# Extra TensorE matmuls between the excess transpose and the fast/general branch

A Trainium2 kernel in raw Bass, reviewed for correctness before it was run.

## The reference

~~~python
import numpy as np
import jax
import jax.numpy as jnp
def _softmax(x, axis=-1):
    return jax.nn.softmax(x, axis=axis)
def _gelu(x):
    return jax.nn.gelu(x, approximate=True)
def _silu(x):
    return jax.nn.silu(x)
def _sigmoid(x):
    return jax.nn.sigmoid(x)
def _layernorm(x, axis=-1, eps=1e-05):
    m = jnp.mean(x, axis=axis, keepdims=True)
    v = jnp.var(x, axis=axis, keepdims=True)
    return (x - m) / jnp.sqrt(v + eps)
def _scatter_add(tgt, idx, src, axis=0):
    return tgt.at[idx].add(src)
def _segment_sum(src, seg, n):
    return jax.ops.segment_sum(src, seg, n)
kernel_name = 'mk_gnn_preln_d1_gnn_r8_cd0185'
def setup_inputs(seed: int=0):
    np.random.seed(seed)
    _w = jnp.asarray
    def _rec_inputs():
        import jax
        import jax.numpy as jnp
        _gk = jax.random.key(seed)
        x = -0.0003713 + 1 * jax.random.normal(jax.random.fold_in(_gk, 1), (12500, 128), jnp.float32)
        src = jax.random.randint(jax.random.fold_in(_gk, 2), (200000,), 0, 12500, jnp.int32)
        dst = jax.random.randint(jax.random.fold_in(_gk, 3), (200000,), 0, 12500, jnp.int32)
        _o = jnp.argsort(dst, stable=True)
        src = src[_o]
        dst = dst[_o]
        edge_attr_128 = 5.93493e-05 + 1.00006 * jax.random.normal(jax.random.fold_in(_gk, 11), (200000, 128), jnp.float32)
        return (x, src, dst, edge_attr_128)
    x, src, dst, edge_attr_128 = _rec_inputs()
    def _L0_gnn_setup():
        import jax, jax.numpy as jnp
        import numpy as np
        N_NODES = 12500
        N_EDGES = 75000
        D_NODE = 128
        D_EDGE = 128
        HIDDEN = 128
        LN_EPS = 1e-05
        key = jax.random.key(seed)
        ks = jax.random.split(key, 12)
        x = jax.random.normal(ks[0], (N_NODES, D_NODE), dtype=jnp.float32)
        edge_index = jax.random.randint(ks[1], (2, N_EDGES), 0, N_NODES, dtype=jnp.int64)
        edge_attr = jax.random.normal(ks[2], (N_EDGES, D_EDGE), dtype=jnp.float32)
        in_dim = D_NODE + D_EDGE
        s1 = 1.0 / np.sqrt(in_dim)
        s2 = 1.0 / np.sqrt(HIDDEN)
        W1 = jax.random.uniform(ks[3], (in_dim, HIDDEN), minval=-s1, maxval=s1, dtype=jnp.float32)
        b1 = jax.random.uniform(ks[4], (HIDDEN,), minval=-s1, maxval=s1, dtype=jnp.float32)
        W2 = jax.random.uniform(ks[5], (HIDDEN, HIDDEN), minval=-s2, maxval=s2, dtype=jnp.float32)
        b2 = jax.random.uniform(ks[6], (HIDDEN,), minval=-s2, maxval=s2, dtype=jnp.float32)
        W3 = jax.random.uniform(ks[7], (HIDDEN, D_NODE), minval=-s2, maxval=s2, dtype=jnp.float32)
        b3 = jax.random.uniform(ks[8], (D_NODE,), minval=-s2, maxval=s2, dtype=jnp.float32)
        ln_w = jnp.ones((D_NODE,), dtype=jnp.float32)
        ln_b = jnp.zeros((D_NODE,), dtype=jnp.float32)
        return {'x': x, 'edge_index': edge_index, 'edge_attr': edge_attr, 'W1': W1, 'b1': b1, 'W2': W2, 'b2': b2, 'W3': W3, 'b3': b3, 'ln_w': ln_w, 'ln_b': ln_b}
    _L0_gnn_all = _L0_gnn_setup()
    _L0_gnn_in = {k: v for k, v in _L0_gnn_all.items() if k in ('W1', 'b1', 'W2', 'b2', 'W3', 'b3', 'ln_w', 'ln_b')}
    del _L0_gnn_all
    return {'x': x, 'src': src, 'dst': dst, 'edge_attr_128': edge_attr_128, 'L0_gnn_W1': _L0_gnn_in['W1'], 'L0_gnn_b1': _L0_gnn_in['b1'], 'L0_gnn_W2': _L0_gnn_in['W2'], 'L0_gnn_b2': _L0_gnn_in['b2'], 'L0_gnn_W3': _L0_gnn_in['W3'], 'L0_gnn_b3': _L0_gnn_in['b3'], 'L0_gnn_ln_w': _L0_gnn_in['ln_w'], 'L0_gnn_ln_b': _L0_gnn_in['ln_b']}
def reference(x, src, dst, edge_attr_128, L0_gnn_W1, L0_gnn_b1, L0_gnn_W2, L0_gnn_b2, L0_gnn_W3, L0_gnn_b3, L0_gnn_ln_w, L0_gnn_ln_b):
    import jax
    import jax.numpy as jnp
    def _L0_gnn_ref(x, edge_index, edge_attr, W1, b1, W2, b2, W3, b3, ln_w, ln_b):
        import jax, jax.numpy as jnp
        import numpy as np
        N_NODES = 12500
        N_EDGES = 75000
        D_NODE = 128
        D_EDGE = 128
        HIDDEN = 128
        LN_EPS = 1e-05
        col = edge_index[1]
        agg = jax.ops.segment_sum(edge_attr, col, num_segments=x.shape[0])
        h = jnp.concatenate([x, agg], axis=-1)
        h = jax.nn.relu(h @ W1 + b1)
        h = jax.nn.relu(h @ W2 + b2)
        h = h @ W3 + b3
        mu = jnp.mean(h, axis=-1, keepdims=True)
        var = jnp.mean(jnp.square(h - mu), axis=-1, keepdims=True)
        h = (h - mu) * jax.lax.rsqrt(var + LN_EPS) * ln_w + ln_b
        return h
    edge_index = jnp.stack([src, dst])
    h = jnp.maximum(_layernorm(x, axis=-1), 0.0)
    x = x + _L0_gnn_ref(h, edge_index, edge_attr_128, L0_gnn_W1, L0_gnn_b1, L0_gnn_W2, L0_gnn_b2, L0_gnn_W3, L0_gnn_b3, L0_gnn_ln_w, L0_gnn_ln_b)
    return x
_drawn_inputs = setup_inputs
def setup_inputs(seed=0):
    import zlib
    import numpy as np
    out = dict(_drawn_inputs(seed))
    spreads = {'L0_gnn_ln_w': (1.0, 0.2), 'L0_gnn_ln_b': (0.0, 0.1)}
    factors = {'L0_gnn_b1': 3.368}
    for name, (base, spread) in spreads.items():
        noise = np.random.default_rng([zlib.crc32(name.encode()), seed]).standard_normal(out[name].shape)
        drawn = base * np.exp(spread * noise) if base else spread * noise
        out[name] = jnp.asarray(drawn.astype(out[name].dtype))
    for name, factor in factors.items():
        out[name] = (out[name] * factor).astype(out[name].dtype)
    return out
~~~

## The kernel before

This version passed the check below.

Parts that the change does not touch are left out, as marked.

~~~python
from contextlib import ExitStack
import numpy as np
import concourse.bass as bass
from concourse import mybir
F32 = mybir.dt.float32
I32 = mybir.dt.int32
ALU = mybir.AluOpType
ACT = mybir.ActivationFunctionType
AX = mybir.AxisListType
P = 128
NODES, EDGES, D = 12500, 200000, 128
EPS = 1e-5
PER = 3
CHUNK = P * PER
WIN = 32
QC = P // WIN
HALF = QC // 2
LANDED = 2 * 16
QUAD = QC * CHUNK
QUADS = EDGES // QUAD
CHUNKS = QUADS * QC
TAIL0 = EDGES - CHUNK
DONE = CHUNKS * CHUNK - TAIL0
OCT = 2 * QC
GROUPS = NODES // CHUNK
LAST = GROUPS
LAST0 = GROUPS * CHUNK
LAST_PER = 2
LAST_N = NODES - LAST0
LAST_P = LAST_N // LAST_PER
LAST_CUT = LAST_P // 16 * 16
LAST_PARTS = ((0, LAST_CUT), (LAST_CUT, LAST_P))
ROWT = -(-(CHUNKS + 1) // P)
LROW = CHUNKS - (ROWT - 1) * P
NCOL = ROWT * P
RING = 8
SLACK = 96
NODES_PER_CHUNK = 24
BANK = 512
WINDOWS = -(-NODES // BANK)
AGG = WINDOWS * BANK
BLOCK = 12
BLOCKS = EDGES // (P * BLOCK)
REST = EDGES - BLOCKS * P * BLOCK
RP = 64
RC = REST // RP
TRIPLES = BLOCKS * BLOCK // 3 + 2
XAHEAD = 3
AHEAD = 6
OUT_PARTS = ((0, 48), (48, 96), (96, P))
STEPS = GROUPS - 1
ROUNDS = (STEPS - 3) // 2
STORED_EARLY = 8
WTS = 6 * 16
def gnn_kernel(nc, x, dst, edges, w1, b1, w2, b2, w3, b3, lnw, lnb, out):
    assert GROUPS == 32 and QUADS == 4 * STEPS + AHEAD and LAST_P * LAST_PER == LAST_N and RC * RP == REST
    with ExitStack() as ctx:
        def sb(name, shape, dt=F32):
            return ctx.enter_context(nc.sbuf_tensor(name, shape, dt))
        def sem(name):
            return ctx.enter_context(nc.semaphore(name))
        ring = sb("ring", [P, RING, QC * PER * D])
        agg = sb("agg", [P, AGG])
        xs = sb("xs", [P, GROUPS * CHUNK + LAST_PER * D])
        dst_i = sb("dst_i", [P, ROWT, CHUNK], I32)
        local = sb("local", [P, ROWT * CHUNK])
        local3 = local[:, :].rearrange("p (t k) -> p t k", t=ROWT)
        local_t = sb("local_t", [P, PER, NCOL])
        onehot = sb("onehot", [P, 2, OCT, PER, WIN])
        part = sb("part", [P, 2, D])
        place = sb("place", [P, 2, P])
        iota = sb("iota", [P, BANK])
        ident = sb("ident", [P, P])
        pidx = sb("pidx", [P, 1])
        widx = sb("widx", [P, 1])
        least = sb("least", [P, ROWT])
        turn = sb("turn", [P, ROWT])
        span = sb("span", [P, ROWT])
        least_row = sb("least_row", [1, NCOL])
        base_i = sb("base_i", [1, 3 + QUADS + 1 + 2], I32)
        row_at = sb("row_at", [P, QUADS + 1])
        rows_at = sb("rows_at", [P, AHEAD])
        excess = sb("excess", [P, 5])
        excess1 = sb("excess1", [P, 1])
        worst = sb("worst", [1, 1])
        flag_i = sb("flag_i", [1, 1], I32)
        signs = sb("signs", [1, 2, P])
        eps = sb("eps", [P, 1])
        root = sb("root", [P, 1])
        w1x = sb("w1x", [P, P])
        w1a = sb("w1a", [P, P])
        w2s = sb("w2s", [P, P])
        w3s = sb("w3s", [P, P])
        b1s = sb("b1s", [P, 1])
        b2s = sb("b2s", [P, 1])
        vec_row = sb("vec_row", [1, 3, D])
        vecs = sb("vecs", [P, 3, D])
        b3s, lnws, lnbs = (vecs[:, k, :] for k in range(3))
        x_stats = sb("x_stats", [P, PER, 6])
        x_mv = sb("x_mv", [P, PER, 2])
        x_std = sb("x_std", [P, PER])
        x_rstd = sb("x_rstd", [P, PER])
        x_shift = sb("x_shift", [P, PER])
        h = sb("h", [P, PER, D])
        h_t = sb("h_t", [P, CHUNK])
        h_last_t = sb("h_last_t", [P, LAST_N])
        hid1 = sb("hid1", [P, CHUNK])
        hid2 = sb("hid2", [P, PER, P])
        y = sb("y", [P, PER, D])
        z = sb("z", [P, PER, D])
        y_stats = sb("y_stats", [P, PER, 6])
        y_mv = sb("y_mv", [P, PER, 2])
        y_std = sb("y_std", [P, PER])
        y_rstd = sb("y_rstd", [P, PER])
        y_last_rstd = sb("y_last_rstd", [P, LAST_PER])
        def bank(name):
            return ctx.enter_context(nc.psum_tensor(name, [P, BANK], F32))
        part_ps = [bank("part_ps0"), bank("part_ps1")]
        place_ps = [bank("place_ps0"), bank("place_ps1")]
        ht_ps, hid1_ps, hid2_ps, y_ps = bank("ht_ps"), bank("hid1_ps"), bank("hid2_ps"), bank("y_ps")
        y_last_ps = part_ps[1]
        dst_padded = sem("dst_padded")
        dst_loaded = sem("dst_loaded")
        x_loaded = [sem("x_loaded_even"), sem("x_loaded_odd")]
        last_x_loaded = sem("last_x_loaded")
        wts_loaded = sem("wts_loaded")
        vec_loaded = sem("vec_loaded")
        vec_spread = sem("vec_spread")
        vecs_ready = sem("vecs_ready")
        iotas_ready = sem("iotas_ready")
        widx_ready = sem("widx_ready")
        eps_ready = sem("eps_ready")
        ident_ready = sem("ident_ready")
        agg_zeroed = sem("agg_zeroed")
        least_ready = sem("least_ready")
        local_ready = sem("local_ready")
        span_ready = sem("span_ready")
        least_t_done = sem("least_t_done")
        least_row_ready = sem("least_row_ready")
        local_t_done = sem("local_t_done")
        local_t_ready = sem("local_t_ready")
        tail_masked = sem("tail_masked")
        base_ready = sem("base_ready")
        row_at_done = sem("row_at_done")
        row_at_ready = sem("row_at_ready")
        excess_ready = sem("excess_ready")
        excess_t_done = sem("excess_t_done")
        worst_ready = sem("worst_ready")
        flag_ready = sem("flag_ready")
        edges_loaded = [sem(f"edges_loaded{k}") for k in range(RING)]
        onehot_ready = sem("onehot_ready")
        seg_done = sem("seg_done")
        part_copied = sem("part_copied")
        rows_ready = sem("rows_ready")
        place_ready = sem("place_ready")
        placed = sem("placed")
        added = sem("added")
        dve_went_on = sem("dve_went_on")
        pool_went_on = sem("pool_went_on")
        dst2_loaded = sem("dst2_loaded")
        dst2_ready = sem("dst2_ready")
        block_loaded = [sem("block_loaded0"), sem("block_loaded1")]
        rest_loaded = sem("rest_loaded")
        block_done = sem("block_done")
        dense_ready = sem("dense_ready")
        dense_used = sem("dense_used")
        zeros_ready = sem("zeros_ready")
        window_done = sem("window_done")
        window_free = sem("window_free")
        x_stats_done = sem("x_stats_done")
        x_mv_ready = sem("x_mv_ready")
        x_std_ready = sem("x_std_ready")
        x_rstd_done = sem("x_rstd_done")
        x_shift_ready = sem("x_shift_ready")
        h_ready = sem("h_ready")
        h_transposed = sem("h_transposed")
        ht_ready = sem("ht_ready")
        x_biased = sem("x_biased")
        hid1_done = sem("hid1_done")
        hid1_ready = sem("hid1_ready")
        hid2_done = sem("hid2_done")
        hid2_ready = sem("hid2_ready")
        y_done = sem("y_done")
        y_evacuated = sem("y_evacuated")
        y_stats_done = sem("y_stats_done")
        y_mv_ready = sem("y_mv_ready")
        y_std_ready = sem("y_std_ready")
        y_rstd_done = sem("y_rstd_done")
        y_centered = sem("y_centered")
        out_ready = sem("out_ready")
        z_scaled = sem("z_scaled")
        full_out_ready = sem("full_out_ready")
        stored = sem("stored")
        def half_of_edges(q, k):
            return edges[bass.ds(q * QUAD + k * (QUAD // 2), QUAD // 2), :].rearrange("(s p j) f -> p s (j f)", p=P, j=PER)
# ... lines 196 to 218 left out
        with nc.Block() as block:
            @block.sync
            def _(sp):
# ... lines 222 to 269 left out
                    def step(i, par, pairs, g=None, parts=()):
                        load_x(i + XAHEAD, (par + XAHEAD) % 2, pairs + (par + XAHEAD) // 2)
                        for k in range(4):
                            reload(4 * i + RING + AHEAD + k, (4 * par + AHEAD + k) % RING)
                            if k in parts:
                                store_part(g, parts[k])
                    step(0, 0, 0)
                    with sp.Fori(0, ROUNDS - STORED_EARLY) as t:
                        step(2 * t + 1, 1, t)
                        step(2 * t + 2, 0, t + 1)
                    with sp.Fori(ROUNDS - STORED_EARLY, ROUNDS) as t:
                        g = t - (ROUNDS - STORED_EARLY)
                        step(2 * t + 1, 1, t, g, {0: 0, 3: 1})
                        step(2 * t + 2, 0, t + 1, g, {2: 2})
                    sp.wait_ge(seg_done, QUADS - RING + 1)
                    tail = QUADS % RING
                    sp.dma_start(ring[:, tail, 0:PER * D],
                                 edges[TAIL0:EDGES, :].rearrange("(p j) f -> p (j f)", j=PER)).then_inc(edges_loaded[tail], 16)
                    pairs = (GROUPS - 2 - STORED_EARLY) // 2
                    for k in range(pairs):
                        store_two(STORED_EARLY + 2 * k)
                    for g in range(STORED_EARLY + 2 * pairs, GROUPS - 1):
                        store(g)
                    store_last(GROUPS)
                    singles = GROUPS - STORED_EARLY - 2 * pairs
                    sp.wait_ge(stored, 16 * (len(OUT_PARTS) * STORED_EARLY + pairs + singles + len(LAST_PARTS)))
                def general():
                    d2 = dst_i[:, :, :].rearrange("p t k -> p (t k)")
                    sp.dma_start(d2[:, 0:BLOCKS * BLOCK].rearrange("p (b c) -> p b c", c=BLOCK),
                                 dst[0:BLOCKS * P * BLOCK].rearrange("(b p c) -> p b c", p=P, c=BLOCK)
                                 ).then_inc(dst2_loaded, 16)
                    sp.dma_start(d2[0:RP, BLOCKS * BLOCK:BLOCKS * BLOCK + RC],
                                 dst[EDGES - REST:EDGES].rearrange("(p c) -> p c", c=RC)).then_inc(dst2_loaded, 16)
                    for k in range(RING):
                        sp.wait_ge(edges_loaded[k], LANDED)
                    sp.dma_start(ring[0:RP, 4, 0:RC * D],
                                 edges[EDGES - REST:EDGES, :].rearrange("(p c) f -> p (c f)", c=RC)).then_inc(rest_loaded, 16)
                    with sp.Fori(0, WINDOWS) as w:
                        with sp.Fori(0, BLOCKS // 2) as b:
                            for par in range(2):
                                sp.wait_ge(block_done, w * BLOCKS + 2 * b + par + 1)
                                sp.dma_start(ring[:, par, :],
                                             edges[bass.ds((2 * b + par) * P * BLOCK, P * BLOCK), :]
                                             .rearrange("(p c) f -> p (c f)", c=BLOCK)).then_inc(block_loaded[par], 16)
                    load_x(XAHEAD, XAHEAD % 2, XAHEAD // 2)
                    with sp.Fori(2, GROUPS // 2) as t:
                        load_x(2 * t, 0, t)
                        load_x(2 * t + 1, 1, t)
                    with sp.Fori(0, GROUPS) as g:
                        store(g)
                    store_last(GROUPS + 1)
                    sp.wait_ge(stored, 16 * (GROUPS + len(LAST_PARTS)))
                branch(sp, fast, general)
            @block.tensor
            def _(pe):
                pe.wait_ge(ident_ready, 1)
                pe.wait_ge(vec_loaded, 3 * 16)
                nc.tensor.matmul(y_ps[:, 0:3 * D], signs[0:1, 0, :], vec_row[0:1, :, :].rearrange("o k f -> o (k f)"),
                                 start=True, stop=True).then_inc(vec_spread, 1)
                pe.wait_ge(least_ready, 1)
                for t in range(ROWT):
                    row = part_ps[t // 4][0:1, (t % 4) * P:(t % 4 + 1) * P]
                    last = nc.tensor.matmul(row, least[:, t:t + 1], ident[:, :], start=True, stop=True)
                last.then_inc(least_t_done, 1)
                pe.wait_ge(local_ready, 1)
                banks = [ht_ps, hid1_ps, hid2_ps]
                for t in range(ROWT):
                    if t >= len(banks):
                        pe.wait_ge(local_t_ready, t - len(banks) + 1)
                    for j in range(PER):
                        last = nc.tensor.transpose(banks[t % 3][:, j * P:(j + 1) * P], local3[:, t, j::PER], ident[:, :])
                    last.then_inc(local_t_done, 1)
                pe.wait_ge(least_row_ready, 1)
                for s in range(QC):
                    o = place_ps[0][s * WIN:(s + 1) * WIN, 0:QUADS + 1]
                    nc.tensor.matmul(o, signs[0:1, 0, 0:WIN], least_row[0:1, s:s + 4 * QUADS + 1:QC], start=True, stop=False)
                    last = nc.tensor.matmul(o, signs[0:1, 1, 0:WIN], least_row[0:1, 0:4 * QUADS + 1:QC], start=False, stop=True)
                last.then_inc(row_at_done, 1)
                def seg(q, par_q, load_count, oct_ready=None):
                    slot = par_q % RING
                    pe.wait_ge(edges_loaded[slot], load_count)
                    if oct_ready is not None:
                        pe.wait_ge(onehot_ready, oct_ready)
                    e = ring_slot(slot)
                    oct_par, first = (par_q // 2) % 2, (par_q % 2) * QC
                    for j in range(PER):
                        for s in range(QC):
                            last = nc.tensor.matmul(part_ps[par_q % 2][s * WIN:(s + 1) * WIN, 0:D],
                                                    onehot[:, oct_par, first + s, j, :],
                                                    e[:, s, j * D:(j + 1) * D], start=(j == 0), stop=(j == PER - 1))
                    last.then_inc(seg_done, 1)
                def put(q, par_q, rows=P, free=True):
                    pe.wait_ge(part_copied, q + 1)
                    pe.wait_ge(place_ready, q + 1)
                    if free:
                        pe.wait_ge(added, q - 1)
                    nc.tensor.matmul(place_ps[par_q % 2][:, 0:P], part[0:rows, par_q % 2, :], place[0:rows, par_q % 2, :],
                                     start=True, stop=True).then_inc(placed, 1)
                def transpose_h(g):
                    rows, per = shape(g)
                    pe.wait_ge(h_ready, nth(g))
                    if rows == P:
                        pe.wait_ge(ht_ready, nth(g) - 1)
                    for j in range(per):
                        last = nc.tensor.transpose(ht_ps[:, j * rows:(j + 1) * rows], h[0:rows, j, :], ident[0:rows, 0:rows])
                    last.then_inc(h_transposed, 1)
                def layer1_x(g):
                    n = shape(g)[0] * shape(g)[1]
                    pe.wait_ge(ht_ready, nth(g))
                    t = h_t if n == CHUNK else h_last_t
                    nc.tensor.matmul(hid1_ps[:, 0:n], w1x[:, :], t[:, :], start=True, stop=False)
                def layer1_sums(g, sums=None):
                    n = shape(g)[0] * shape(g)[1]
                    if sums is not None:
                        pe.wait_ge(added, sums)
                    nc.tensor.matmul(hid1_ps[:, 0:n], w1a[:, :], agg[:, bass.ds(g * CHUNK, n)],
                                     start=False, stop=True).then_inc(hid1_done, 1)
                def layer1(g, sums=None):
                    layer1_x(g)
                    layer1_sums(g, sums)
                def layer2(g):
                    n = shape(g)[0] * shape(g)[1]
                    pe.wait_ge(hid1_ready, g + 1)
                    nc.tensor.matmul(hid2_ps[:, 0:n], w2s[:, :], hid1[:, 0:n], start=True, stop=True).then_inc(hid2_done, 1)
                def layer3(g):
                    pe.wait_ge(hid2_ready, g + 1)
                    pe.wait_ge(y_evacuated, g + 1)
                    for j in range(PER):
                        last = nc.tensor.matmul(y_ps[:, j * D:(j + 1) * D], hid2[:, j, :], w3s[:, :], start=True, stop=True)
                    last.then_inc(y_done, 1)
                def layer3_last_bias():
                    nc.tensor.matmul(y_last_ps[0:LAST_P, 0:LAST_PER * D].rearrange("p (j f) -> p j f", j=LAST_PER),
                                     signs[0:1, 0, 0:LAST_P],
                                     b3s[0:1, :].unsqueeze(1).to_broadcast([1, LAST_PER, D]), start=True, stop=False)
                def layer3_last():
                    pe.wait_ge(hid2_ready, LAST + 1)
                    for j in range(LAST_PER):
                        last = nc.tensor.matmul(y_last_ps[0:LAST_P, j * D:(j + 1) * D], hid2[:, j, 0:LAST_P], w3s[:, :],
                                                start=False, stop=j == LAST_PER - 1)
                    last.then_inc(y_done, 1)
                for q in range(2):
                    seg(q, q, LANDED, 1)
                transpose_h(LAST)
                pe.wait_ge(excess_ready, 1)
                nc.tensor.matmul(place_ps[1][0:1, 0:P], excess1[:, 0:1], ident[:, :], start=True, stop=True).then_inc(excess_t_done, 1)
                def fast():
                    pe.wait_ge(wts_loaded, WTS)
                    for q in range(AHEAD):
                        if q >= 2:
                            pe.wait_ge(part_copied, q - 1)
                            seg(q, q, LANDED, q // 2 + 1)
                        if q >= 1:
                            put(q - 1, q - 1, free=q >= 3)
                    transpose_h(0)
                    def step(i, par, pairs):
                        for k in range(4):
                            turn_q = 4 * par + AHEAD + k
                            q = 4 * i + AHEAD + k
                            seg(q, turn_q, LANDED * (pairs + turn_q // RING + 1),
                                2 * i + AHEAD // 2 + k // 2 + 1 if k % 2 == 0 else None)
                            put(q - 1, turn_q - 1)
                            if k == 0:
                                layer1(i, 4 * i + AHEAD - 1)
                            elif k == 1:
                                layer2(i)
                            elif k == 2:
                                layer3(i)
                            else:
                                transpose_h(i + 1)
                    with pe.Fori(0, (STEPS - 1) // 2) as t:
                        step(2 * t, 0, t)
                        step(2 * t + 1, 1, t)
                    q, g = QUADS - 4, GROUPS - 2
                    def loads_of(quad):
                        return LANDED * (quad // RING + 1)
                    layer1_x(g)
                    seg(q, q, loads_of(q), q // 2 + 1)
                    put(q - 1, q - 1)
                    layer1_sums(g, q - 1)
                    put(q, q)
                    transpose_h(g + 1)
                    seg(q + 1, q + 1, loads_of(q + 1))
                    layer2(g)
                    put(q + 1, q + 1)
                    layer1_x(g + 1)
                    seg(q + 2, q + 2, loads_of(q + 2), q // 2 + 2)
                    layer3(g)
                    put(q + 2, q + 2)
                    seg(q + 3, q + 3, loads_of(q + 3))
                    layer1_sums(g + 1, QUADS - 1)
                    put(q + 3, q + 3)
                    slot = QUADS % RING
                    pe.wait_ge(onehot_ready, QUADS // 2 + 1)
                    pe.wait_ge(edges_loaded[slot], loads_of(QUADS) - LANDED + 16)
                    for j in range(PER):
                        last = nc.tensor.matmul(part_ps[QUADS % 2][0:WIN, 0:D], onehot[:, (QUADS // 2) % 2, 0, j, :],
                                                ring[:, slot, j * D:(j + 1) * D], start=(j == 0), stop=(j == PER - 1))
                    last.then_inc(seg_done, 1)
                    layer2(g + 1)
                    layer1_x(LAST)
                    put(QUADS, QUADS, rows=WIN)
                    layer3_last_bias()
                    layer3(g + 1)
                    layer1_sums(LAST, QUADS + 1)
                    layer2(LAST)
                    layer3_last()
                def general():
                    pe.wait_ge(wts_loaded, WTS)
                    pe.wait_ge(zeros_ready, 1)
                    pe.wait_ge(rest_loaded, 16)
                    acc = part_ps[0]
                    def triple(lhs, n, par, count, stop=False):
                        pe.wait_ge(dense_ready, count)
                        for c in range(n):
                            rows = lhs(c).shape[0]
                            last = nc.tensor.matmul(acc[:, :], lhs(c), ring[0:rows, 2 + par, c * BANK:(c + 1) * BANK],
                                                    start=False, stop=stop and c == n - 1)
                        last.then_inc(dense_used, 1)
                        return last
                    with pe.Fori(0, WINDOWS) as w:
                        pe.wait_ge(window_free, w + 1)
                        nc.tensor.matmul(acc[:, :], place[:, 0, :], iota[:, :], start=True, stop=False)
                        with pe.Fori(0, BLOCKS // 2) as b:
                            for par in range(2):
                                pe.wait_ge(block_loaded[par], w * (8 * BLOCKS) + b * 16 + 16)
                                for k in range(BLOCK // 3):
                                    triple(lambda c: ring[:, par, (3 * k + c) * D:(3 * k + c + 1) * D], 3, k % 2,
                                           w * TRIPLES + b * (2 * BLOCK // 3) + par * (BLOCK // 3) + k + 1)
                                nc.tensor.matmul(place_ps[0][0:1, 0:1], ident[:, 0:1], ident[:, 0:1],
                                                 start=True, stop=True).then_inc(block_done, 1)
                        triple(lambda c: ring[0:RP, 4, c * D:(c + 1) * D], 3, 0, w * TRIPLES + TRIPLES - 1)
                        triple(lambda c: ring[0:RP, 4, (3 + c) * D:(4 + c) * D], RC - 3, 1, w * TRIPLES + TRIPLES, stop=True)
                        nc.tensor.matmul(place_ps[0][0:1, 0:1], ident[:, 0:1], ident[:, 0:1],
                                         start=True, stop=True).then_inc(window_done, 1)
                    pe.wait_ge(window_free, WINDOWS + 1)
                    with pe.Fori(0, GROUPS) as g:
                        transpose_h(g)
                        layer1(g)
                        layer2(g)
                        layer3(g)
                    layer1(LAST)
                    layer2(LAST)
                    layer3_last_bias()
                    layer3_last()
                branch(pe, fast, general)
            @block.scalar
            def _(act):
                for k, a in enumerate((b3, lnw, lnb)):
                    act.dma_start(vec_row[0:1, k, :], a.rearrange("(o f) -> o f", o=1)).then_inc(vec_loaded, 16)
                act.wait_ge(eps_ready, 1)
                nc.scalar.activation(root[:, :], eps[:, :], ACT.Sqrt)
                act.wait_ge(dst_loaded, 3 * 16)
                for t, a in ((w1x, w1[0:P, :]), (w1a, w1[P:2 * P, :]), (w2s, w2), (w3s, w3),
                             (b1s, b1.rearrange("(p o) -> p o", o=1)), (b2s, b2.rearrange("(p o) -> p o", o=1))):
                    act.dma_start(t[:, :], a).then_inc(wts_loaded, 16)
                act.wait_ge(vec_spread, 1)
                nc.scalar.activation(vecs[:, :, :], y_ps[:, 0:3 * D].rearrange("p (k f) -> p k f", k=3), ACT.Copy).then_inc(vecs_ready, 1)
                act.wait_ge(least_t_done, 1)
                nc.scalar.activation(least_row[0:1, 0:4 * P], part_ps[0][0:1, :], ACT.Copy)
                nc.scalar.activation(least_row[0:1, 4 * P:NCOL], part_ps[1][0:1, 0:NCOL - 4 * P], ACT.Copy).then_inc(least_row_ready, 1)
                banks = [ht_ps, hid1_ps, hid2_ps]
                for t in range(ROWT):
                    act.wait_ge(local_t_done, t + 1)
                    nc.scalar.activation(local_t[:, :, t * P:(t + 1) * P],
                                         banks[t % 3][:, 0:CHUNK].rearrange("p (j s) -> p j s", j=PER), ACT.Copy
                                         ).then_inc(local_t_ready, 1)
                def copy_part(q, par_q, rows=P):
                    act.wait_ge(seg_done, q + 1)
                    nc.scalar.activation(part[0:rows, par_q % 2, :], part_ps[par_q % 2][0:rows, 0:D], ACT.Copy
                                         ).then_inc(part_copied, 1)
                def x_sqrt(g):
                    rows, per = shape(g)
                    act.wait_ge(x_mv_ready, nth(g))
                    nc.scalar.activation(x_std[0:rows, 0:per], x_mv[0:rows, 0:per, 1], ACT.Sqrt, bias=eps[0:rows, 0:1]
                                         ).then_inc(x_std_ready, 1)
                def normalise(g):
                    rows, per = shape(g)
                    act.wait_ge(x_shift_ready, nth(g))
                    for j in range(per):
                        last = nc.scalar.activation(h[0:rows, j, :], xg(g, j), ACT.Relu, bias=x_shift[0:rows, j:j + 1],
                                                    scale=x_rstd[0:rows, j:j + 1])
                    last.then_inc(h_ready, 1)
                def copy_ht(g):
                    rows, per = shape(g)
                    act.wait_ge(h_transposed, nth(g))
                    t = h_t if rows == P else h_last_t
                    nc.scalar.activation(t[:, :].rearrange("f (p j) -> f j p", j=per),
                                         ht_ps[:, 0:rows * per].rearrange("f (j p) -> f j p", j=per), ACT.Copy
                                         ).then_inc(ht_ready, 1)
                def relu1(g):
                    n = shape(g)[0] * shape(g)[1]
# ... lines 561 to 575 left out
                def fast():
# ... lines 577 to 584 left out
                    def step(i, first=False, more_x=False):
# ... lines 586 to 597 left out
                        if more_x:
                            x_sqrt(i + 2)
                            normalise(i + 2)
                    step(0, first=True)
                    with act.Fori(1, STEPS - 2) as i:
                        step(i)
                    step(STEPS - 2, more_x=True)
                    q, g = QUADS - 4, GROUPS - 2
                    copy_part(q, q)
# ... lines 607 to 614 left out
                    y_sqrt(g)
                    copy_part(QUADS, QUADS, rows=WIN)
                    relu2(g + 1)
                    relu1(LAST)
# ... lines 619 to 641 left out
            def _(pool):
                kw = dict(allow_small_or_imprecise_dtypes=True)
                nc.gpsimd.iota(iota[:, :], [[1, BANK]], base=0, channel_multiplier=0, **kw)
                nc.gpsimd.iota(pidx[:, :], [[0, 1]], base=0, channel_multiplier=1, **kw)
# ... lines 646 to 649 left out
                def rows_of(q, n, made):
                    if made:
                        pool.wait_ge(place_ready, q)
                    nc.gpsimd.tensor_copy(rows_at[:, 0:n], row_at[:, bass.ds(q, n)]).then_inc(rows_ready, 1)
                def placement(q, par_q, k, count, free=True):
                    if k == 0:
                        pool.wait_ge(rows_ready, count)
# ... lines 657 to 669 left out
                def fast():
# ... lines 671 to 676 left out
                    def step(i):
                        rows_of(4 * i + AHEAD, 4, True)
                        for k in range(4):
                            placement(4 * i + AHEAD + k, k, k, i + 2)
                        bias_x(i + 1)
                    with pool.Fori(0, STEPS) as i:
                        step(i)
                    rows_of(QUADS, 1, True)
                    placement(QUADS, QUADS, 0, STEPS + 2)
                    g = GROUPS - 1
# ... lines 687 to 695 left out
            def _(dve):
# ... lines 697 to 713 left out
                def shift_x(g):
                    rows, per = shape(g)
                    dve.wait_ge(x_rstd_done, nth(g))
                    nc.vector.scalar_tensor_tensor(x_shift[0:rows, 0:per], x_mv[0:rows, 0:per, 0], -1.0, x_rstd[0:rows, 0:per],
                                                   ALU.mult, ALU.mult).then_inc(x_shift_ready, 1)
                def make_onehot(m, par, free=True):
                    if free:
                        dve.wait_ge(seg_done, 2 * m - 2)
                    nc.vector.tensor_tensor(
                        onehot[:, par % 2, :, :, :],
                        iota[:, 0:WIN].unsqueeze(1).unsqueeze(1).to_broadcast([P, OCT, PER, WIN]),
                        local_t[:, :, bass.ds(m * OCT, OCT)].rearrange("p j s -> p s j").unsqueeze(3).to_broadcast([P, OCT, PER, WIN]),
                        ALU.is_equal).then_inc(onehot_ready, 1)
                nc.vector.memset(dst_i[:, ROWT - 1, :], 0).then_inc(dst_padded, 1)
# ... lines 728 to 733 left out
                dve.wait_ge(iotas_ready, 1)
                nc.vector.tensor_scalar(ident[:, :], iota[:, 0:P], pidx[:, 0:1], None, ALU.is_equal).then_inc(ident_ready, 1)
                for s in range(QC):
                    rows = slice(s * WIN, (s + 1) * WIN)
                    last = nc.vector.tensor_scalar(widx[rows, :], pidx[rows, :], float(s * WIN), None, ALU.subtract)
                last.then_inc(widx_ready, 1)
                dve.wait_ge(dst_loaded, 3 * 16)
# ... lines 741 to 754 left out
                dve.wait_ge(row_at_done, 1)
                nc.vector.tensor_scalar(row_at[:, :], place_ps[0][:, 0:QUADS + 1], widx[:, 0:1], None, ALU.add).then_inc(row_at_ready, 1)
                dve.wait_ge(span_ready, 1)
                dve.wait_ge(row_at_ready, 1)
# ... lines 759 to 763 left out
                dve.wait_ge(span_ready, 2)
                nc.vector.tensor_scalar(excess[:, 0:1], excess[:, 0:1], float(WIN - 1), None, ALU.subtract)
                nc.vector.tensor_scalar(excess[:, 1:2], excess[:, 1:2], float(P - 1), None, ALU.subtract)
                nc.vector.tensor_scalar(excess[:, 2:3], excess[:, 2:3], -1.0, None, ALU.mult).then_inc(span_ready, 1)
# ... lines 768 to 775 left out
                dve.wait_ge(excess_t_done, 1)
                nc.vector.tensor_reduce(worst[:, :], place_ps[1][0:1, 0:P], AX.X, ALU.max).then_inc(worst_ready, 1)
                dve.wait_ge(worst_ready, 1)
                nc.vector.tensor_scalar(flag_i[:, :], worst[:, :], 0.0, None, ALU.is_le).then_inc(flag_ready, 1)
# ... lines 780 to 784 left out
                def add(q, par_q, base):
# ... lines 786 to 788 left out
                    v = agg[:, bass.ds(base, P)]
                    nc.vector.tensor_tensor(v, place_ps[par_q % 2][:, 0:P], v, ALU.add).then_inc(added, 1)
                def take_y(g):
                    dve.wait_ge(y_done, g + 1)
# ... lines 793 to 846 left out
                def fast():
# ... lines 848 to 863 left out
                    def step(i, par, pairs, first=False, more_x=False):
# ... lines 865 to 890 left out
                        if not first:
                            scale_y(i - 1)
                            output(i - 1)
                    step(0, 0, 0, first=True)
                    with dve.Fori(0, (STEPS - 3) // 2) as t:
                        step(2 * t + 1, 1, t)
                        step(2 * t + 2, 0, t + 1)
                    step(STEPS - 2, 1, (STEPS - 2) // 2, more_x=True)
                    q, g = QUADS - 4, GROUPS - 2
                    make_onehot(q // 2 + 1, 0)
# ... lines 901 to 972 left out
_INS = ["x", "dst", "edge_attr_128", "L0_gnn_W1", "L0_gnn_b1", "L0_gnn_W2", "L0_gnn_b2", "L0_gnn_W3", "L0_gnn_b3",
        "L0_gnn_ln_w", "L0_gnn_ln_b"]
def kernel(**inputs):
# ... lines 976 to 979 left out
    for name in _INS:
        a = np.ascontiguousarray(inputs[name])
        arrays[f"in_{name}"] = a
        args.append(nc.dram_tensor(f"in_{name}", a.shape, mybir.dt.from_np(a.dtype), kind="ExternalInput").ap())
    args.append(nc.dram_tensor("out_x", (NODES, D), F32, kind="ExternalOutput").ap())
# ... lines 985 to 988 left out
~~~

## The change

While VectorE reduces the transposed excess row to a flag and the engines wait to branch, TensorE would otherwise sit idle and its clock could drop. The change fills that gap with `SPARE = 20` small identity matmuls, so that the segment matmuls after the branch start on a warm array. Their results go to columns `P:P + WIN` of `place_ps[1]`, which nothing reads, and they touch no semaphore.

~~~diff
--- before.py
+++ after.py
@@ -46,8 +46,9 @@
 RC = REST // RP
 TRIPLES = BLOCKS * BLOCK // 3 + 2
 XAHEAD = 3
 AHEAD = 6
+SPARE = 20
 OUT_PARTS = ((0, 48), (48, 96), (96, P))
 STEPS = GROUPS - 1
 ROUNDS = (STEPS - 3) // 2
 STORED_EARLY = 8
@@ -411,8 +412,10 @@
                     seg(q, q, LANDED, 1)
                 transpose_h(LAST)
                 pe.wait_ge(excess_ready, 1)
                 nc.tensor.matmul(place_ps[1][0:1, 0:P], excess1[:, 0:1], ident[:, :], start=True, stop=True).then_inc(excess_t_done, 1)
+                for _ in range(SPARE):
+                    nc.tensor.matmul(place_ps[1][0:WIN, P:P + WIN], ident[:, 0:WIN], ident[:, 0:WIN], start=True, stop=True)
                 def fast():
                     pe.wait_ge(wts_loaded, WTS)
                     for q in range(AHEAD):
                         if q >= 2:
~~~

## The check

The check is the build for the chip, then a run in the instruction-level simulator with its race detector on. The run must end, and the outputs must be finite and agree with the reference within bounds. The ways it can end:

A. it passes
B. a data race: two accesses to the same memory (SBUF, PSUM or DRAM) that nothing orders, a PSUM bank conflict among them
C. a semaphore race: a wait that different increments can meet, or an increment or clear that is not ordered with a wait and can change what the wait sees
D. deadlock or hang: instructions wait on each other for ever, whether the build finds the cycle, the simulator stops, or the run times out
E. NaN or inf turns up in an output or on the way
F. wrong values: finite, but they differ from the reference by more than the check allows
G. a read of memory that was never written or still holds another tile's data, or an access out of bounds
H. the build refuses the kernel: no space, an operand or instruction that the hardware rules do not allow, or a check of the builder such as low-precision accumulation
I. the chip stops the program with an error

## The review, before the run

**The scratch output in `place_ps[1]` (least trusted).** The new loop writes `place_ps[1][0:WIN, P:P + WIN]`, which is partitions 0-31 and columns 128-159. `bank()` allocates `[P, BANK]` F32 with BANK = 512. One `place_ps` tensor is therefore exactly one 2 KiB bank, and the scratch columns share a bank with columns 0-127.

Just before the loop, PE writes `place_ps[1][0:1, 0:P]` and attaches `.then_inc(excess_t_done, 1)`. VectorE then runs `dve.wait_ge(excess_t_done, 1)` followed by `nc.vector.tensor_reduce(worst[:, :], place_ps[1][0:1, 0:P], AX.X, ALU.max)`. That read is in partition 0, the same bank and the same quadrant as the 20 scratch writes.

**What orders the two.** The increment sits on the matmul before the loop, so VectorE is released when that matmul completes. The 20 new matmuls have no wait in front of them and follow in the PE queue. PE next meets VectorE's progress only at the branch, where the decision comes from `flag_i`, signalled by `flag_ready` after the reduce. By then all 20 matmuls have been issued.

So the reduce is ordered after the excess matmul and before the code in `fast()`. It is not ordered against any of the 20. Semaphores order neither "spares before reduce" nor "reduce before spares".

**Timing.** Even at the roughly 25 ns issue floor, 20 matmuls span about 0.5 µs, and longer for fp32 on a cold array. The reduce reads 128 elements at about 1 ns each plus fixed cost, and starts as soon as the semaphore arrives. The overlap is the expected case.

**Disjoint columns do not help.** The Trainium skill's page "PSUM — Partial Sum Buffer" says a TensorE write against a VectorE read in one bank and 32-partition quadrant collides even at different columns, and the hardware does not arbitrate. An address-only check would see no overlap. A bank-aware check reports a conflict.

**How the old code treats banks.** It hands over whole banks:
- `put` waits `added, q - 1` before rewriting a `place_ps` bank.
- The `local_t` transposes rotate over three banks behind `local_t_ready`.
- `layer3` waits `y_evacuated`.
- `part_ps` reuse sits behind `part_copied`.

The untouched PE code shown therefore never writes a bank while another engine reads it. That the earlier version passed does not show that such sharing is tolerated.

**Checked and found safe:**
- Written bits: each spare uses `start=True, stop=True` and clears bits in quadrant 0 of this bank. No accumulation group is open there, the excess data stays in place, and `put(1, 1)` later starts its own group.
- Spare against spare: these are same-engine matmuls, which complete in program order, and nobody reads the result.
- `put(1, 1, free=False)` writes `place_ps[1]` only after the branch, and the flag depends on the reduce. This is ordered.
- `place_ps[0]`, holding the `row_at` values, is not touched by the change.
- Operands: `ident` was written before `ident_ready`, which PE waits on at its start. Both operands are [128, 32] and the output is [32, 32], all F32, starting at partition 0 and inside the bank.
- Semaphore counts: the loop has no increments. `excess_t_done` still reaches 1, and `seg_done`, `placed` and `added` are unchanged.
- Deadlock: the new matmuls wait on nothing, so PE still reaches the branch.
- Values: columns 128-159 of `place_ps[1]` have no reader. `add` takes `0:P` only.
- Space: no new tensor or semaphore is allocated.

The remaining doubt is whether the detector works by bank or by bytes. If by bytes only, nothing else in the change fails.

Chances: A 15%, B 79%, C 1%, D 1%, E 0.5%, F 1%, G 1%, H 1%, I 0.5%.

Forecast: B

## The result

The version failed with a data race.

~~~text
PsumBankConflict: PSUM bank conflict (core 0): DVE READ(place_ps1) and the earlier PE WRITE(place_ps1) both use PSUM bank 3, partitions 0-31, and nothing orders them: the earlier instruction is PE instruction #67 and engine DVE is only synchronized with PE instructions through #56. Two engines may not access one 2048-byte PSUM bank within the same 32-partition quadrant at the same time, reads included and whether or not their bytes overlap (here partitions 0-31 on PE and 0-0 on DVE): the bank is one single-ported RAM per partition and the hardware does not arbitrate. On trn2 the NEFF runs to completion and NRT reports TRAINIUM_NC_ERROR_TYPE_PSUM_COLLISION (NRT_EXEC_COMPLETED_WITH_ERR, code 1004), a colliding read can return corrupted data and a colliding Activation or DVE write is mostly dropped; measured for every pairing of a PE write, an Activation read or write and a DVE read or write in one block, clean across quadrants and across banks. Order the two with a semaphore wait, or put them on different banks. (neuron-cc's scheduler fences such pairs, in a pass concourse does not run; Tile serializes the accesses to each PSUM bank.)
Prior Instruction I-793 :  PE Matmult out=[dt.float32@place_ps1_set+128:[[512, 32], [1, 32]]] in=[dt.float32@ident_set:[[128, 128], [1, 32]], dt.float32@ident_set:[[128, 128], [1, 32]]] start_tensor_calc=True stop_tensor_calc=True tile_size=(128, 32) tile_position=(0, 0) 
Current Instruction I-1840 : DVE TensorReduce wait:S[excess_t_done]>=1 out=[dt.float32@worst_set:[[1, 1], [1, 1]]] in=[dt.float32@place_ps1_set:[[512, 1], [1, 128]]] op=AluOpType.max axis=AxisListType.X  update:S[worst_ready]++1
~~~

## The repair

A later version passed the same check. Against the failing version:

~~~diff
--- before.py
+++ after.py
@@ -407,20 +407,21 @@
                     for j in range(LAST_PER):
                         last = nc.tensor.matmul(y_last_ps[0:LAST_P, j * D:(j + 1) * D], hid2[:, j, 0:LAST_P], w3s[:, :],
                                                 start=False, stop=j == LAST_PER - 1)
                     last.then_inc(y_done, 1)
                 for q in range(2):
                     seg(q, q, LANDED, 1)
                 transpose_h(LAST)
                 pe.wait_ge(excess_ready, 1)
                 nc.tensor.matmul(place_ps[1][0:1, 0:P], excess1[:, 0:1], ident[:, :], start=True, stop=True).then_inc(excess_t_done, 1)
+                pe.wait_ge(local_t_ready, ROWT)
                 for _ in range(SPARE):
-                    nc.tensor.matmul(place_ps[1][0:WIN, P:P + WIN], ident[:, 0:WIN], ident[:, 0:WIN], start=True, stop=True)
+                    nc.tensor.matmul(hid2_ps[0:WIN, 0:WIN], ident[:, 0:WIN], ident[:, 0:WIN], start=True, stop=True)
                 def fast():
                     pe.wait_ge(wts_loaded, WTS)
                     for q in range(AHEAD):
                         if q >= 2:
                             pe.wait_ge(part_copied, q - 1)
                             seg(q, q, LANDED, q // 2 + 1)
                         if q >= 1:
                             put(q - 1, q - 1, free=q >= 3)
                     transpose_h(0)
~~~

## Why

**The fault.** Two lines set it up, in this order on PE:
- `nc.tensor.matmul(place_ps[1][0:1, 0:P], excess1[:, 0:1], ident[:, :], start=True, stop=True).then_inc(excess_t_done, 1)`
- the new loop over `range(SPARE)`, which writes `place_ps[1][0:WIN, P:P + WIN]`.

VectorE runs `dve.wait_ge(excess_t_done, 1)` and then reduces `place_ps[1][0:1, 0:P]` into `worst`. `place_ps[1]` is `[P, BANK]` F32, and 512 × 4 bytes is 2048, so the tensor is one bank. The scratch output is in partitions 0-31 and the reduce reads partition 0. Both are in quadrant 0 of that bank, and their different columns do not separate them.

The increment belongs to the matmul in front of the loop. It releases VectorE just as PE goes on to 20 more writes to the same bank. No wait holds those writes back until the reduce is done, and no increment tells VectorE before the reduce that they have finished.

**The numbers in the message.** CHUNKS is 130 × 4 = 520, so ROWT is 5. The PE matmuls and transposes up to the excess matmul are:
- 1 for `vec_spread`
- 5 for `least`
- 15 for `local3`
- 8 for `row_at`
- 24 for the two `seg` calls
- 2 for `transpose_h(LAST)`
- 1 for the excess matmul

They sum to 56. That agrees with "only synchronized with PE instructions through #56". By the same count #67 is the eleventh spare matmul. The message prints its output as `place_ps1_set+128` with 32 columns, and the reader as the `TensorReduce` that waits on `excess_t_done`.

**The repair.** The cure is the changed destination, `hid2_ps[0:WIN, 0:WIN]`. After it, `place_ps[1]` sees three accesses in this stretch. The excess matmul writes it, `excess_t_done` lets the reduce read it, and `put` writes it again only in the code after the branch. The conflicting pair no longer exists, so this is a true cure and not a way of quieting the checker.

The new `pe.wait_ge(local_t_ready, ROWT)` deals with the new bank. `hid2_ps` is `banks[2]` in the `local_t` transposes, and ScalarE copies it out at `t` = 2. Before this point PE's own waits on `local_t_ready` reach only 1 (at `t` = 3) and 2 (at `t` = 4), so they do not cover that copy. Waiting for 5 does, and 3 would be enough for this bank alone (not run). The next PE write to `hid2_ps` is `layer2`, later in the same PE queue. Its `hid2_done` increment therefore also follows the spare matmuls.

SPARE, the input operands and the flags stay the same in the repair, so the cure does not lie in them.

**Not settled.** No run has the new bank without the wait. PE's earlier waits, such as the one on `h_ready`, may already cover the copy through lines left out. The message does not say why it names #67 rather than another spare. No run shows whether the spare matmuls gain any time.

Other orderings should also work: keep the old bank and have PE wait on `worst_ready` before the loop, or put the increment on the last spare matmul, which delays the flag (both not run).

## On a chip

Yes, harm is likely when the two overlap in time. The page "PSUM — Partial Sum Buffer" of the Trainium skill reports that a TensorE write meeting a VectorE read in one bank and quadrant, even at disjoint columns, raises a collision error (status 1004), and that colliding reads mostly return wrong data. By the code, a wrong element would enter the maximum that becomes `worst`, and could so change `flag_i`.

## The review in hindsight

The review was right in both letter and cause. The deciding step was to see that the increment "sits on the matmul before the loop" and to conclude that semaphores order "neither "spares before reduce" nor "reduce before spares"". It then compared the two accesses by bank and quadrant instead of by column, which is how the tool's message puts it.

Two small flaws remain. It left open "whether the detector works by bank or by bytes", although the check's own list puts a PSUM bank conflict among the data races. And "The untouched PE code shown therefore never writes a bank while another engine reads it" is a claim about all of that code drawn from four handshakes. The forecast did not need it.

## What to carry to other kernels

When instructions are added after one that signals a consumer, ask what the consumer reads once released, and whether the added writes share that PSUM bank and 32-partition quadrant. Columns that nobody reads are not free scratch while another engine uses that bank and quadrant. When scratch moves to another bank, find that bank's last read or write on every other engine and check that a wait covers it, and check that the next one there waits for the scratch writes.
